# A change to a kernel

A Trainium2 kernel in raw Bass. Each change is traced through the code before it is run; then its result is given, and at the end why.

## The inputs

From the reference program:

~~~python
kernel_name = 'mk_conv_attn_hybrid_d2_conv_nchw128_r2_78ef41'
_drawn_inputs = setup_inputs
def setup_inputs(seed: int=0):
    np.random.seed(seed)
    _w = jnp.asarray
    def _rec_inputs():
        import jax
        import jax.numpy as jnp
        _gk = jax.random.key(seed)
        x = -0.0005207 + 1.001 * jax.random.normal(jax.random.fold_in(_gk, 1), (4, 64, 32, 32), jnp.float32)
        return x
    x = _rec_inputs()
    def _L0_conv_setup():
        import jax, jax.numpy as jnp
        import numpy as np
        B, C, H, W = (4, 64, 32, 32)
        MEDIA_C = 32
        key = jax.random.key(seed)
        ks = jax.random.split(key, 5)
        return {'x': jax.random.normal(ks[0], (B, C, H, W), dtype=jnp.float32), 'wq': jax.random.normal(ks[1], (MEDIA_C, C), dtype=jnp.float32) * (1.0 / np.sqrt(C)), 'wk': jax.random.normal(ks[2], (MEDIA_C, C), dtype=jnp.float32) * (1.0 / np.sqrt(C)), 'wv': jax.random.normal(ks[3], (MEDIA_C, C), dtype=jnp.float32) * (1.0 / np.sqrt(C)), 'wo': jax.random.normal(ks[4], (C, MEDIA_C), dtype=jnp.float32) * (1.0 / np.sqrt(MEDIA_C))}
    _L0_conv_all = _L0_conv_setup()
    _L0_conv_in = {k: v for k, v in _L0_conv_all.items() if k in ('wq', 'wk', 'wv', 'wo')}
    del _L0_conv_all
    def _L1_attn_setup():
        import jax, jax.numpy as jnp
        import numpy as np
        key = jax.random.key(seed)
        inputs = jax.random.normal(key, (4, 2048, 64), dtype=jnp.float32)
        return {'inputs': inputs}
    _L1_attn_all = _L1_attn_setup()
    _L1_attn_in = {k: v for k, v in _L1_attn_all.items() if k in ()}
    del _L1_attn_all
    def _L1_ffn_setup():
        import jax, jax.numpy as jnp
        import numpy as np
        B, N, D, C, E, K = (8, 4096, 64, 64, 8, 2)
        key = jax.random.key(seed)
        k0, k1, k2 = jax.random.split(key, 3)
        x = jax.random.normal(k0, (B, N, D), dtype=jnp.float32)
        router_w = jax.random.normal(k1, (D, E), dtype=jnp.float32) * 0.05
        router_b = jnp.zeros((E,), dtype=jnp.float32)
        expert_w = jax.random.normal(k2, (E, D, C), dtype=jnp.float32) * (1.0 / np.sqrt(D))
        expert_b = jnp.zeros((E, C), dtype=jnp.float32)
        return {'x': x, 'router_w': router_w, 'router_b': router_b, 'expert_w': expert_w, 'expert_b': expert_b}
    _L1_ffn_all = _L1_ffn_setup()
    _L1_ffn_in = {k: v for k, v in _L1_ffn_all.items() if k in ('router_w', 'router_b', 'expert_w', 'expert_b')}
    del _L1_ffn_all
    return {'x': x, 'L0_conv_wq': _L0_conv_in['wq'], 'L0_conv_wk': _L0_conv_in['wk'], 'L0_conv_wv': _L0_conv_in['wv'], 'L0_conv_wo': _L0_conv_in['wo'], 'L1_ffn_router_w': _L1_ffn_in['router_w'], 'L1_ffn_router_b': _L1_ffn_in['router_b'], 'L1_ffn_expert_w': _L1_ffn_in['expert_w'], 'L1_ffn_expert_b': _L1_ffn_in['expert_b']}
def setup_inputs(seed=0):
    import zlib
    import numpy as np
    out = dict(_drawn_inputs(seed))
    spreads = {'L1_ffn_router_b': (0.0, 0.1), 'L1_ffn_expert_b': (0.0, 0.274)}
    factors = {}
    for name, (base, spread) in spreads.items():
        noise = np.random.default_rng([zlib.crc32(name.encode()), seed]).standard_normal(out[name].shape)
        drawn = base * np.exp(spread * noise) if base else spread * noise
        out[name] = jnp.asarray(drawn.astype(out[name].dtype))
    for name, factor in factors.items():
        out[name] = (out[name] * factor).astype(out[name].dtype)
    return out
~~~

## The kernel

This version passes the check below. Parts that the changes do not touch are left out, as marked.

~~~python
from contextlib import ExitStack
import concourse.bass as bass
from concourse import mybir
ALU = mybir.AluOpType
ACT = mybir.ActivationFunctionType
AX = mybir.AxisListType
F32 = mybir.dt.float32
F32R = mybir.dt.float32r
F16 = mybir.dt.float16
P = 128
B, C, N, M, E = 4, 64, 1024, 32, 8
CHUNK = 512
T = N // P
EPS = 1e-5
ONE = M
ROW = 3 * M
ROOT_C = float(C) ** 0.5
SHIFT = float(C) / 2
RING = 3
ON_POOL = [0, 2]
ON_VECTOR = 3
SUM_ORDER = [1, 0, 3, 2]
MX_AT = [[], [0], [1, 2], [3], [4, 5], [6, 7], [], []]
FIRST = (["w3", "q", "k", "vx"] + [f"mx{i}" for i in range(T)] + ["mrow"] + [f"st{j}" for j in range(T)]
         + ["q+", "k+", "po", "vx+"])
BODY = []
LAST = []
for j in range(T):
    BODY += ["mrow"] * (j == 7) + [f"s{j}"] + [f"mx{i}" for i in MX_AT[j]] + ["yT-"] * (j == 5)
    LAST += [f"s{j}"]
for j in range(T):
    BODY += [f"st{j}"] + {5: ["wT"], 7: ["rt"]}.get(j, [])
BODY = [(name, n % RING) for n, name in enumerate(BODY)]
BODY += [("q+", 1), ("k+", 2), ("po", 0), ("e0", 1), ("e1", 0), ("vx+", 2), ("e3", 2), ("e2", 1)]
LAST += ["yT-", "wT", "rt", "e0", "e1", "e2", "e3"]
LAST = [(name, n % RING) for n, name in enumerate(LAST)]
FIRST = [(name, n % RING) for n, name in enumerate(FIRST)]
def chunk(h):
    return slice(h * CHUNK, (h + 1) * CHUNK)
def use(uses, name):
    return [n for n, _ in uses].index(name)
def last_use(uses, buf):
    return ([n for n, b in uses if b == buf] or [None])[-1]
def col(tile):
    return (tile % 2) * CHUNK + (tile // 2) * P
def build(nc, x, wq, wk, wv, wo, rw, rb, ew, eb, out):
    ctx = ExitStack()
    with ctx:
        def sb(name, shape, dt=F32):
            return ctx.enter_context(nc.sbuf_tensor(name, shape, dt))
        def sem(name):
            return ctx.enter_context(nc.semaphore(name))
        ident = sb("ident", [P, P])
# ... lines 54 to 56 left out
        minus_half = sb("minus_half", [P, T])
        shift = sb("shift", [P, 1])
        ramp = sb("ramp", [P, T, E])
# ... lines 60 to 67 left out
        e1 = sb("e1", [P, E * C], F32R)
        e2 = sb("e2", [P, E * C], F32R)
        r_in = sb("r_in", [P, E])
        r12 = sb("r12", [P, 2, E], F32R)
        rb_all = sb("rb_all", [P, E])
# ... lines 73 to 86 left out
        prob2 = sb("prob2", [P, 2, N])
        agg = sb("agg", [P, CHUNK])
        rinv1 = sb("rinv1", [P, T])
        tok1 = sb("tok1", [P, T, C])
# ... lines 91 to 96 left out
        zst = sb("zst", [P, N], F16)
        zsw = sb("zsw", [P, N], F16)
        rsum2 = sb("rsum2", [P, T])
        rinv2 = sb("rinv2", [P, T])
        att2 = sb("att2", [P, CHUNK])
        tok2 = sb("tok2", [P, T, C])
        odiv = sb("odiv", [P, T, C])
        stats2 = sb("stats2", [P, T, 6])
        sm2 = sb("sm2", [P, 7, T])
        cen2 = sb("cen2", [P, T, C])
        wdup = sb("wdup", [P, T, 2, C])
        wst = sb("wst", [P, N], F32R)
        lg_1 = sb("lg_1", [P, T, E])
        lg = sb("lg", [P, T, E])
        top8 = sb("top8", [P, T, E])
        cand = sb("cand", [P, 2, T, E])
        cand2 = sb("cand2", [P, T, E])
        landing = sb("landing", [P, 1])
        pick1 = sb("pick1", [P, T, E])
        pick2 = sb("pick2", [P, T, E])
        gm = sb("gm", [P, 7, T])
        gate = sb("gate", [P, 2 * T, E])
# ... lines 119 to 127 left out
        ring = ctx.enter_context(nc.psum_tensor("ring", [P, RING, 2, CHUNK], F32))
        acc1 = ctx.enter_context(nc.psum_tensor("acc1", [P, CHUNK], F32))
        acc2 = ctx.enter_context(nc.psum_tensor("acc2", [P, CHUNK], F32))
        s_fill = sem("ring_filled")
# ... lines 132 to 173 left out
        s_p2 = sem("probs2_ready")
        s_av2 = sem("att2_summed")
        s_att2 = sem("att2_ready")
        s_o = sem("att2_turned")
        s_oT = sem("att2_read")
        s_t2 = sem("rinv2_ready")
        s_tk2 = sem("tok2_ready")
        s_ln2 = sem("ln2_step")
        s_ve2 = sem("var2_ready")
        s_cen2 = sem("centered2_ready")
        s_rs2 = sem("rstd2_ready")
        s_wT = sem("w_transposed")
        s_w = sem("w_ready")
        s_wr = sem("w_rounded")
        s_ws = sem("w_split")
        s_lg1 = sem("logits_first_part")
        s_lg = sem("logits_ready")
        s_top = sem("top2_step")
        s_gap = sem("logit_gap_ready")
        s_eg = sem("gap_exp_ready")
        s_gate = sem("gates_ready")
        s_gT = sem("gates_turned")
        s_gt = sem("gates_transposed")
# ... lines 197 to 204 left out
        s_y = sem("y_ready")
        s_ob = sem("out_ready")
        s_out = sem("out_stored")
        s_ob_free = sem("ob_free")
        RELEASE = {"w3": (s_wts, 3, 3), "q": (s_qks, 2, 2), "k": (s_qks, 2, 4), "vx": (s_vx, 2, 2),
                   "q+": (s_qf, 1, 1), "k+": (s_kf, 1, 1), "vx+": (s_vx, 2, 4),
                   "mrow": (s_mrow, 2, 2), "po": (s_po, 1, 1),
                   "wT": (s_ws, 2, 2), "rt": (s_lg, 1, 1), "yT-": (s_ob, 1, 2)}
        RELEASE.update({f"mx{i}": (s_mx, T, i + 1) for i in range(T)})
        RELEASE.update({f"st{j}": (s_p1, T, j + 1) for j in range(T)})
        RELEASE.update({f"s{j}": (s_p2, T, j + 1) for j in range(T)})
        RELEASE.update({f"e{g}": (s_prod, T // 2, T // 2 + g + 1) for g in range(T // 2)})
        NEXT = {"q+", "k+", "vx+", "mrow", "po"} | {f"mx{i}" for i in range(T)} | {f"st{j}" for j in range(T)}
        def release(name, part, i):
            s, per, at = RELEASE[name]
            image = i + (part == "body" and name in NEXT) - (name == "yT-")
            return s, image * per + at
        def place(part, name, i):
            uses = {"first": FIRST, "body": BODY, "last": LAST}[part]
            idx = use(uses, name)
            k = uses[idx][1]
            before = last_use(uses[:idx], k)
            if part == "first":
                return k, idx, (before, "first", 0) if before else None
            if part == "body":
                before = (before, "body", i) if before else (last_use(BODY, k), "body", i - 1)
                return k, len(FIRST) + i * len(BODY) + idx, before
            before = (before, "last", B - 1) if before else (last_use(BODY, k), "body", B - 2)
            return k, len(FIRST) + (B - 1) * len(BODY) + idx, before
# ... lines 234 to 236 left out
            def then(self, instruction):
                self.n += 1
                instruction.then_inc(self.s, 1)
                self.engine.wait_ge(self.s, self.base + self.n)
            def end(self):
                assert self.n == self.per, (self.n, self.per)
# ... lines 243 to 280 left out
        def _(pool):
# ... lines 282 to 300 left out
            pool.wait_ge(s_pool, 3)
            pool.affine_select(out=tile_mask[:, :], in_=tile_mask[:, :], compare_op=ALU.is_ge, fill=0.0, base=E - 1,
                               pattern=[[E, T]], channel_multiplier=-1).then_inc(s_const, 1)
            def rstd(b, s_ve, s_rs, sm):
                pool.wait_ge(s_ve, b + 1)
                pool.tensor_tensor(sm[:, 3, :], sm[:, 2, :], minus_half[:, :], ALU.pow).then_inc(s_rs, 1)
            def split_x(b, slot):
                pool.wait_ge(s_xr, b + 2)
                first = xst[C:P, :]
                pool.tensor_tensor(first, slot, first.bitcast(F32), ALU.subtract).then_inc(s_xs, 1)
                pool.wait_ge(s_xs, b + 2)
            def split_q(b):
# ... lines 313 to 328 left out
            def residual(b, tree):
                tree.then(pool.tensor_tensor(yres[:, :, :], ysum[:, :, :], tok2[:, :, :], ALU.add))
                pool.wait_ge(s_gbs, b + 2)
                pool.tensor_tensor(y[:, :, :], yres[:, :, :], ybias[:, :, :], ALU.add).then_inc(s_y, 1)
# ... lines 333 to 350 left out
                residual(i, tree)
                tree.end()
            b = B - 1
            rstd(b, s_ve2, s_rs2, sm2)
            for n, g in enumerate(ON_POOL):
                pool.wait_ge(s_prod, (T // 2) * (b + 1) + g + 1)
                pool.tensor_tensor(half[:, :, :, :], prod[:, g, 0:E // 2], prod[:, g, E // 2:E], ALU.add).then_inc(s_half, 1)
                pool.wait_ge(s_half, (T // 2) * (b + 1) + n + 1)
                pool.tensor_tensor(quart[:, :, :, :], half[:, 0:E // 4], half[:, E // 4:E // 2], ALU.add).then_inc(s_tree, 1)
                pool.wait_ge(s_tree, b * (2 * (T // 2) + 1) + n + 1)
                pool.tensor_tensor(ysum[:, 2 * g:2 * g + 2, :], quart[:, 0], quart[:, 1], ALU.add).then_inc(s_tail, 1)
                pool.wait_ge(s_tail, n + 1)
        @block.tensor
        def _(pe):
            def take(part, name, i):
                k, _, before = place(part, name, i)
                if before:
                    pe.wait_ge(*release(*before))
                return ring[:, k]
            def flat(buf):
                return buf.rearrange("p a n -> p (a n)")
# ... lines 372 to 415 left out
            def weigh(acc, stationary, prob, j, s_p, s_sum, b):
                pe.wait_ge(s_p, T * b + j + 1)
                for h in range(2):
                    mm = pe.matmul(acc[h * C:(h + 1) * C, :], stationary[:, j, :], prob[:, j % 2, h * CHUNK:(h + 1) * CHUNK],
                                   start=(j == 0), stop=(j == T - 1))
                if j == T - 1:
                    mm.then_inc(s_sum, 1)
# ... lines 423 to 430 left out
            def u_transposed(b):
                pe.wait_ge(s_gbs, b + 1)
                pe.wait_ge(s_uh, b + 1)
                pe.wait_ge(s_u, b + 1)
                for which, bank in ((1, acc2), (0, acc1)):
                    for tile in range(T):
                        c = col(tile)
                        mm = pe.transpose(bank[:, :].bitcast(F16)[:, c:c + P],
                                          uhl[:, tile, which:which + 2, :].rearrange("p a c -> p (a c)"), ident_h[:, :])
                    mm.then_inc(s_uT, 1)
            def scores2(part, i, b, j):
                buf = take(part, f"s{j}", i)
                if j == 0:
                    pe.wait_ge(s_z, 2 * (b + 1))
                z = zst[:, col(j):col(j) + P]
                for h in range(2):
                    pe.matmul(buf[:, h, :], z, zst[:, h * CHUNK:(h + 1) * CHUNK], start=True, stop=False)
                    mm = pe.matmul(buf[:, h, :], z, zsw[:, h * CHUNK:(h + 1) * CHUNK], start=False, stop=True)
                mm.then_inc(s_fill, 1)
            y_flat = y[:, :, :].rearrange("p t c -> p (t c)")
            def back_transposed(part, i, name, src, s_src, value):
                buf = take(part, name, i)
                pe.wait_ge(s_src, value)
                for t in range(4):
                    mm = pe.transpose(buf[:, 0, t * P:(t + 1) * P], src[:, t * P:(t + 1) * P], ident[:, :])
                mm.then_inc(s_fill, 1)
            def att2_transposed(b):
                pe.wait_ge(s_att2, b + 1)
                for t in range(4):
                    mm = pe.transpose(acc2[:, t * P:(t + 1) * P], att2[:, t * P:(t + 1) * P], ident[:, :])
                mm.then_inc(s_o, 1)
            def w_transposed(part, i, b):
                buf = take(part, "wT", i)
                for h in range(2):
                    pe.wait_ge(s_w, 2 * b + h + 1)
                    for tile in range(h, T, 2):
                        c = col(tile)
                        mm = pe.transpose(flat(buf)[:, c:c + P], wdup[:, tile].rearrange("p a c -> p (a c)"), ident[:, :])
                    mm.then_inc(s_fill if h else s_wT, 1)
            def route(part, i, b):
                buf = take(part, "rt", i)
                pe.wait_ge(s_ws, 2 * (b + 1))
                for tile in range(T):
                    toks = wst[:, col(tile):col(tile) + P]
                    mm = pe.matmul(buf[:, 0, tile * 2 * E:(tile + 1) * 2 * E], toks, r12[:, :, :].rearrange("p a e -> p (a e)"),
                                   start=True, stop=True)
                mm.then_inc(s_fill, 1)
            def experts(part, i, b, g):
                buf = take(part, f"e{g}", i)
                for h in range(2):
                    toks = wst[:, col(2 * g + h):col(2 * g + h) + P]
                    pe.matmul(buf[:, h, :], toks, e1[:, :], start=True, stop=False)
                    mm = pe.matmul(buf[:, h, :], toks, e2[:, :], start=False, stop=True)
                mm.then_inc(s_fill, 1)
            def gates_transposed(b):
                pe.wait_ge(s_oT, b + 1)
                pe.wait_ge(s_gate, b + 1)
                pe.transpose(acc2[:, 0:P], gate[:, :, :].rearrange("p t e -> p (t e)"), ident[:, :]).then_inc(s_gT, 1)
# ... lines 489 to 492 left out
            def keep_clock(n):
                for _ in range(n):
                    pe.matmul(acc1[:, :], filler[:, 0:P], filler[:, :], start=True, stop=True)
# ... lines 496 to 564 left out
                u_transposed(i + 1)
                experts("body", i, i, 2)
            b = B - 1
            for j in range(T):
                scores2("last", b, b, j)
                if j:
                    weigh(acc2, u, prob2, j - 1, s_p2, s_av2, b)
            weigh(acc2, u, prob2, T - 1, s_p2, s_av2, b)
            att2_transposed(b)
            back_transposed("last", b, "yT-", y_flat, s_y, b + 1)
            keep_clock(26)
            w_transposed("last", b, b)
            keep_clock(4)
            route("last", b, b)
            experts("last", b, b, 0)
            experts("last", b, b, 1)
            experts("last", b, b, 2)
            keep_clock(8)
            gates_transposed(b)
            keep_clock(5)
            experts("last", b, b, 3)
            pe.wait_ge(s_tk2, B)
            pe.wait_ge(s_gt, B)
            for t in SUM_ORDER:
                part_sum = (acc1, acc2)[t // 2][:, t % 2 * P:(t % 2 + 1) * P]
# ... lines 590 to 606 left out
        def _(act):
            def filled(part, name, i):
                k, n, _ = place(part, name, i)
                act.wait_ge(s_fill, n + 1)
                return ring[:, k]
            def flat(buf):
                return buf.rearrange("p a n -> p (a n)")
            def round_x(slot):
                act.activation(xst[:, :], slot, ACT.Copy).then_inc(s_xr, 1)
# ... lines 616 to 633 left out
            def exp2(part, i, j):
                act.activation(prob2[:, j % 2, :], flat(filled(part, f"s{j}", i)), ACT.Exp, bias=shift[:, :],
                               accum_out=rsum2[:, j:j + 1]).then_inc(s_p2, 1)
            def copy_sums(dst, src, s_sum, b, s_ready):
                act.wait_ge(s_sum, b + 1)
                act.activation(dst, src, ACT.Copy).then_inc(s_ready, 1)
            def copy_high(b):
                act.wait_ge(s_un, b + 1)
                act.activation(uhl[:, :, 2, :], u[:, :, :], ACT.Copy).then_inc(s_uh, 1)
            def stack_swapped(b):
                act.wait_ge(s_uT, 2 * b + 1)
                act.activation(zsw[:, :], acc2[:, :].bitcast(F16), ACT.Copy).then_inc(s_z, 1)
            def round_w(part, i, b):
                k, used, _ = place(part, "wT", i)
                for h in range(2):
                    if h:
                        act.wait_ge(s_fill, used + 1)
                    else:
                        act.wait_ge(s_wT, b + 1)
                    act.activation(wst[:, h * CHUNK:(h + 1) * CHUNK], ring[:, k, h, :], ACT.Copy).then_inc(s_wr, 1)
            def gap_exp(b):
                act.wait_ge(s_gap, b + 1)
                act.activation(gm[:, 3, :], gm[:, 2, :], ACT.Exp).then_inc(s_eg, 1)
            def copy_gates(b):
                act.wait_ge(s_gT, b + 1)
                act.activation(gate_t[:, :], acc2[0:T * E, 0:P], ACT.Copy).then_inc(s_gt, 1)
            def result(part, name, i, image):
                buf = filled(part, name, i)
                act.wait_ge(s_ob_free, image + 1)
                act.activation(ob[:, :], buf[:, 0, :], ACT.Copy).then_inc(s_ob, 1)
# ... lines 664 to 720 left out
                copy_high(i + 1)
                stack_swapped(i + 1)
            b = B - 1
            for j in range(T):
                exp2("last", b, j)
            copy_sums(att2[:, :], acc2[:, :], s_av2, b, s_att2)
            result("last", "yT-", b, b)
            round_w("last", b, b)
            gap_exp(b)
            copy_gates(b)
            act.wait_ge(s_ob_free, B + 1)
            for half_sum in range(2):
                act.wait_ge(s_yT, 2 * (half_sum + 1))
                cols = slice(half_sum * CHUNK // 2, (half_sum + 1) * CHUNK // 2)
                act.activation(ob[:, cols], (acc1, acc2)[half_sum][:, 0:CHUNK // 2], ACT.Copy).then_inc(s_ob, 1)
        @block.vector
        def _(dve):
            def filled(part, name, i):
                k, n, _ = place(part, name, i)
                dve.wait_ge(s_fill, n + 1)
                return ring[:, k]
            def flat(buf):
                return buf.rearrange("p a n -> p (a n)")
            def wide(a, n):
                return a.unsqueeze(2).to_broadcast([P, T, n])
            def row_max(part, i, tile):
                dve.tensor_reduce(rowmax[:, tile:tile + 1], flat(filled(part, f"mx{tile}", i)), AX.X, ALU.max).then_inc(s_mx, 1)
            def negate_max(b):
                dve.wait_ge(s_mx, T * (b + 1))
                hi = nmax[:, :, ROW:ROW + 1]
                rm = rowmax[:, :].unsqueeze(2)
                dve.tensor_scalar(hi, rm, -1.0, None, ALU.mult).then_inc(s_nm, 1)
                dve.wait_ge(s_nm, 2 * b + 1)
                dve.scalar_tensor_tensor(out=nmax[:, :, ROW + 1:ROW + 2], in0=rm, scalar=-1.0, in1=hi.bitcast(F32),
                                         op0=ALU.mult, op1=ALU.subtract).then_inc(s_nm, 1)
# ... lines 756 to 758 left out
            def tokens1(part, i, b):
# ... lines 760 to 764 left out
                dve.tensor_tensor(tdiv[:, :, :].rearrange("p (a t) c -> p a t c", a=2), po[:, :, :, 0:C],
                                  r4.to_broadcast([P, 2, 4, C]), ALU.mult).then_inc(s_po, 1)
                dve.wait_ge(s_po, b + 1)
                dve.wait_ge(s_vx, 2 * b + 2)
                dve.tensor_tensor(tok1[:, :, :], tdiv[:, :, :], xt[:, :, :], ALU.add).then_inc(s_tk1, 1)
            def norm_stats(tok, s_tok, stats, sm, cen, s_ln, s_ve, s_cen, b):
                dve.wait_ge(s_tok, b + 1)
                ln = Steps(dve, s_ln, 3, b)
                for tile in range(T):
                    last = dve.bn_stats(stats[:, tile, :], tok[:, tile, :])
                ln.then(last)
                mean_e, var_e, mean_o, var_o = (stats[:, :, k] for k in (1, 2, 4, 5))
                dve.tensor_tensor(sm[:, 0, :], mean_e, mean_o, ALU.subtract)
                dve.scalar_tensor_tensor(out=sm[:, 4, :], in0=var_e, scalar=C * EPS, in1=var_o, op0=ALU.add, op1=ALU.add)
                ln.then(dve.tensor_tensor(sm[:, 1, :], mean_e, mean_o, ALU.add))
                dve.scalar_tensor_tensor(out=sm[:, 5, :], in0=sm[:, 0, :], scalar=C / 4.0, in1=sm[:, 0, :],
                                         op0=ALU.mult, op1=ALU.mult)
                ln.then(dve.tensor_scalar(sm[:, 6, :], sm[:, 1, :], -ROOT_C / 2, None, ALU.mult))
                ln.end()
                dve.tensor_tensor(sm[:, 2, :], sm[:, 4, :], sm[:, 5, :], ALU.add).then_inc(s_ve, 1)
                dve.scalar_tensor_tensor(out=cen[:, :, :], in0=tok[:, :, :], scalar=ROOT_C, in1=wide(sm[:, 6, :], C),
                                         op0=ALU.mult, op1=ALU.add).then_inc(s_cen, 1)
            def normalize1(b):
                dve.wait_ge(s_cen1, b + 1)
                dve.wait_ge(s_rs1, b + 1)
                dve.tensor_tensor(u[:, :, :], cen1[:, :, :], wide(sm1[:, 3, :], C), ALU.mult).then_inc(s_un, 1)
                dve.wait_ge(s_un, b + 1)
                dve.tensor_copy(uhl[:, :, 0, :], u[:, :, :]).then_inc(s_uh1, 1)
                dve.wait_ge(s_uh1, b + 1)
                dve.tensor_tensor(uhl[:, :, 1, :], u[:, :, :], uhl[:, :, 0, :], ALU.subtract).then_inc(s_u, 1)
# ... lines 795 to 797 left out
            def tokens2(b):
                dve.wait_ge(s_p2, T * (b + 1))
                dve.reciprocal(rinv2[:, :], rsum2[:, :]).then_inc(s_t2, 1)
                dve.wait_ge(s_t2, b + 1)
                dve.wait_ge(s_o, b + 1)
                dve.tensor_tensor(odiv[:, :, :], acc2[:, :].rearrange("p (t c) -> p t c", c=C), wide(rinv2[:, :], C),
                                  ALU.mult).then_inc(s_oT, 1)
                dve.wait_ge(s_oT, b + 1)
                dve.wait_ge(s_y, b + 1)
                dve.tensor_tensor(tok2[:, :, :], odiv[:, :, :], tok1[:, :, :], ALU.add).then_inc(s_tk2, 1)
            def normalize2(b):
                dve.wait_ge(s_cen2, b + 1)
                dve.wait_ge(s_rs2, b + 1)
                for h in range(2):
                    tiles = slice(h, T, 2)
                    shape = [P, T // 2, 2, C]
                    dve.tensor_tensor(wdup[:, tiles, :, :], cen2[:, tiles, :].unsqueeze(2).to_broadcast(shape),
                                      sm2[:, 3, tiles].unsqueeze(2).unsqueeze(3).to_broadcast(shape), ALU.mult).then_inc(s_w, 1)
            def split_w(part, i, b):
                k, _, _ = place(part, "wT", i)
                for h in range(2):
                    dve.wait_ge(s_wr, 2 * b + h + 1)
                    lo = wst[C:P, h * CHUNK:(h + 1) * CHUNK]
                    dve.tensor_tensor(lo, ring[C:P, k, h, :], lo.bitcast(F32), ALU.subtract).then_inc(s_ws, 1)
            def top2(part, i, b):
                buf = filled(part, "rt", i)
                parts = buf[:, 0, 0:2 * T * E].rearrange("p (t a e) -> p t a e", a=2, e=E)
                dve.tensor_tensor(lg_1[:, :, :], parts[:, :, 0, :],
                                  rb_all[:, :].unsqueeze(1).to_broadcast([P, T, E]), ALU.add).then_inc(s_lg1, 1)
                dve.wait_ge(s_lg1, b + 1)
                dve.tensor_tensor(lg[:, :, :], parts[:, :, 1, :], lg_1[:, :, :], ALU.add).then_inc(s_lg, 1)
                dve.wait_ge(s_lg, b + 1)
                top = Steps(dve, s_top, 9, b)
                dve.tensor_copy(landing[:, :], lg[:, 0, 0:1])
                for tile in range(T):
                    last = dve.max(top8[:, tile, :], lg[:, tile, :])
                top.then(last)
                dve.tensor_tensor(gm[:, 2, :], top8[:, :, 1], top8[:, :, 0], ALU.subtract).then_inc(s_gap, 1)
                both = lg[:, :, :].unsqueeze(1).to_broadcast([P, 2, T, E])
                top.then(dve.tensor_tensor(cand[:, :, :, :], both, top8[:, :, 0:2].rearrange("p t n -> p n t").unsqueeze(3)
                                           .to_broadcast([P, 2, T, E]), ALU.is_equal))
                top.then(dve.tensor_tensor(cand[:, :, :, :], cand[:, :, :, :],
                                           ramp[:, :, :].unsqueeze(1).to_broadcast([P, 2, T, E]), ALU.mult))
                top.then(dve.tensor_reduce(gm[:, 0, :], cand[:, 0, :, :], AX.X, ALU.max))
                top.then(dve.tensor_tensor(pick1[:, :, :], cand[:, 0, :, :], wide(gm[:, 0, :], E), ALU.is_equal))
                dve.scalar_tensor_tensor(out=cand2[:, :, :], in0=pick1[:, :, :], scalar=-2.0 * E, in1=cand[:, 1, :, :],
                                         op0=ALU.mult, op1=ALU.add)
                dve.wait_ge(s_eg, b + 1)
                top.then(dve.tensor_scalar(gm[:, 4, :], gm[:, 3, :], 1.0, None, ALU.add))
                dve.tensor_reduce(gm[:, 1, :], cand2[:, :, :], AX.X, ALU.max)
                top.then(dve.reciprocal(gm[:, 5, :], gm[:, 4, :]))
                dve.tensor_tensor(pick2[:, :, :], cand2[:, :, :], wide(gm[:, 1, :], E), ALU.is_equal)
                top.then(dve.tensor_tensor(gm[:, 6, :], gm[:, 3, :], gm[:, 5, :], ALU.mult))
                dve.tensor_tensor(pick2[:, :, :], pick2[:, :, :], wide(gm[:, 6, :], E), ALU.mult)
                top.then(dve.tensor_tensor(pick1[:, :, :], pick1[:, :, :], wide(gm[:, 5, :], E), ALU.mult))
                top.end()
                dve.tensor_tensor(gate[:, 0:T, :], pick1[:, :, :], pick2[:, :, :], ALU.add).then_inc(s_gate, 1)
            def weigh_experts(part, i, b, g):
                buf = filled(part, f"e{g}", i)
                if g == 0:
                    dve.wait_ge(s_gate, b + 1)
                dve.wait_ge(s_half, (T // 2) * b + g + 1)
                gates = gate[:, 2 * g:2 * g + 2, :].unsqueeze(3).to_broadcast([P, 2, E, C])
                dve.tensor_tensor(prod[:, g].rearrange("p e h c -> p h e c"), buf.rearrange("p h (e c) -> p h e c", c=C),
                                  gates, ALU.mult).then_inc(s_prod, 1)
# ... lines 863 to 923 left out
                weigh_experts("body", i, i, 2)
                weigh_experts("body", i, i, 3)
            b = B - 1
            tokens2(b)
            norm_stats(tok2, s_tk2, stats2, sm2, cen2, s_ln2, s_ve2, s_cen2, b)
            normalize2(b)
            split_w("last", b, b)
            top2("last", b, b)
            for g in range(T // 2):
                weigh_experts("last", b, b, g)
            t = ON_VECTOR
            dve.wait_ge(s_prod, (T // 2) * B + t + 1)
            dve.tensor_reduce(ysum[:, 2 * t:2 * t + 2, :], prod[:, t].rearrange("p e h c -> p h c e"), AX.X,
                              ALU.add).then_inc(s_tail_v, 1)
_INS = ["x", "L0_conv_wq", "L0_conv_wk", "L0_conv_wv", "L0_conv_wo", "L1_ffn_router_w", "L1_ffn_router_b",
        "L1_ffn_expert_w", "L1_ffn_expert_b"]
def kernel(**inputs):
# ... lines 941 to 946 left out
    for name in _INS:
        a = _np.ascontiguousarray(inputs[name])
        arrays[f"in_{name}"] = a
        args.append(nc.dram_tensor(f"in_{name}", a.shape, _mybir.dt.from_np(a.dtype), kind="ExternalInput").ap())
    shape = inputs["x"].shape
    args.append(nc.dram_tensor("out_0", shape, _mybir.dt.float32, kind="ExternalOutput").ap())
# ... lines 953 to 955 left out
~~~

## The check

Each version is built for the chip and then run in the instruction-level simulator with its race detector on. The run must end, and the outputs must be finite and agree with the reference within bounds. A version can fail by a data race, a semaphore race, a deadlock, NaN or inf, wrong values, a read of memory that it has not written, or a refusal by the build. The simulator fills memory that was never written with NaN and refuses most reads of bytes that still belong to an earlier tile.

## Change 1, to the kernel above

~~~diff
--- before.py
+++ after.py
@@ -24,19 +24,25 @@
 FIRST = (["w3", "q", "k", "vx"] + [f"mx{i}" for i in range(T)] + ["mrow"] + [f"st{j}" for j in range(T)]
          + ["q+", "k+", "po", "vx+"])
 BODY = []
-LAST = []
+PARTS = [(j, None) for j in range(T // 2)] + [(j, a) for a in range(2) for j in range(T // 2, T)]
+LAST = [f"s{n}" for n in range(len(PARTS))]
 for j in range(T):
     BODY += ["mrow"] * (j == 7) + [f"s{j}"] + [f"mx{i}" for i in MX_AT[j]] + ["yT-"] * (j == 5)
-    LAST += [f"s{j}"]
 for j in range(T):
     BODY += [f"st{j}"] + {5: ["wT"], 7: ["rt"]}.get(j, [])
 BODY = [(name, n % RING) for n, name in enumerate(BODY)]
 BODY += [("q+", 1), ("k+", 2), ("po", 0), ("e0", 1), ("e1", 0), ("vx+", 2), ("e3", 2), ("e2", 1)]
-LAST += ["yT-", "wT", "rt", "e0", "e1", "e2", "e3"]
 LAST = [(name, n % RING) for n, name in enumerate(LAST)]
+LAST += [("yT-", 0), ("wT", 1), ("e0", 0), ("e1", 1), ("rt2", 2), ("e2", 2), ("e3", 0)]
 FIRST = [(name, n % RING) for n, name in enumerate(FIRST)]
 def chunk(h):
     return slice(h * CHUNK, (h + 1) * CHUNK)
+def half_cols(buf, a):
+    return buf.rearrange("p (h n) -> p h n", h=2)[:, :, a * CHUNK // 2:(a + 1) * CHUNK // 2]
+def half_tiles(a):
+    return slice(a * T // 2, (a + 1) * T // 2)
+def by_chunk(bank):
+    return bank.rearrange("p (h n) -> p h n", h=2)
 def use(uses, name):
     return [n for n, _ in uses].index(name)
 def last_use(uses, buf):
@@ -97,6 +103,7 @@
         zst = sb("zst", [P, N], F16)
         zsw = sb("zsw", [P, N], F16)
         rsum2 = sb("rsum2", [P, T])
+        rsum_half = sb("rsum_half", [P, 2, T // 2])
         rinv2 = sb("rinv2", [P, T])
         att2 = sb("att2", [P, CHUNK])
         tok2 = sb("tok2", [P, T, C])
@@ -176,6 +183,8 @@
         s_att2 = sem("att2_ready")
         s_o = sem("att2_turned")
         s_oT = sem("att2_read")
+        s_rsum = sem("last_sums_ready")
+        s_rt = sem("routed")
         s_t2 = sem("rinv2_ready")
         s_tk2 = sem("tok2_ready")
         s_ln2 = sem("ln2_step")
@@ -209,10 +218,10 @@
         RELEASE = {"w3": (s_wts, 3, 3), "q": (s_qks, 2, 2), "k": (s_qks, 2, 4), "vx": (s_vx, 2, 2),
                    "q+": (s_qf, 1, 1), "k+": (s_kf, 1, 1), "vx+": (s_vx, 2, 4),
                    "mrow": (s_mrow, 2, 2), "po": (s_po, 1, 1),
-                   "wT": (s_ws, 2, 2), "rt": (s_lg, 1, 1), "yT-": (s_ob, 1, 2)}
+                   "wT": (s_ws, 2, 2), "rt": (s_lg, 1, 1), "rt2": (s_lg, 1, 2), "yT-": (s_ob, 1, 2)}
         RELEASE.update({f"mx{i}": (s_mx, T, i + 1) for i in range(T)})
         RELEASE.update({f"st{j}": (s_p1, T, j + 1) for j in range(T)})
-        RELEASE.update({f"s{j}": (s_p2, T, j + 1) for j in range(T)})
+        RELEASE.update({f"s{n}": (s_p2, T, n + 1) for n in range(len(PARTS))})
         RELEASE.update({f"e{g}": (s_prod, T // 2, T // 2 + g + 1) for g in range(T // 2)})
         NEXT = {"q+", "k+", "vx+", "mrow", "po"} | {f"mx{i}" for i in range(T)} | {f"st{j}" for j in range(T)}
         def release(name, part, i):
@@ -301,9 +310,9 @@
             pool.wait_ge(s_pool, 3)
             pool.affine_select(out=tile_mask[:, :], in_=tile_mask[:, :], compare_op=ALU.is_ge, fill=0.0, base=E - 1,
                                pattern=[[E, T]], channel_multiplier=-1).then_inc(s_const, 1)
-            def rstd(b, s_ve, s_rs, sm):
+            def rstd(b, s_ve, s_rs, sm, tiles=slice(0, T)):
                 pool.wait_ge(s_ve, b + 1)
-                pool.tensor_tensor(sm[:, 3, :], sm[:, 2, :], minus_half[:, :], ALU.pow).then_inc(s_rs, 1)
+                pool.tensor_tensor(sm[:, 3, tiles], sm[:, 2, tiles], minus_half[:, tiles], ALU.pow).then_inc(s_rs, 1)
             def split_x(b, slot):
                 pool.wait_ge(s_xr, b + 2)
                 first = xst[C:P, :]
@@ -351,7 +360,8 @@
                 residual(i, tree)
                 tree.end()
             b = B - 1
-            rstd(b, s_ve2, s_rs2, sm2)
+            for a in range(2):
+                rstd(b + a, s_ve2, s_rs2, sm2, half_tiles(a))
             for n, g in enumerate(ON_POOL):
                 pool.wait_ge(s_prod, (T // 2) * (b + 1) + g + 1)
                 pool.tensor_tensor(half[:, :, :, :], prod[:, g, 0:E // 2], prod[:, g, E // 2:E], ALU.add).then_inc(s_half, 1)
@@ -565,25 +575,73 @@
                 u_transposed(i + 1)
                 experts("body", i, i, 2)
             b = B - 1
-            for j in range(T):
-                scores2("last", b, b, j)
-                if j:
-                    weigh(acc2, u, prob2, j - 1, s_p2, s_av2, b)
-            weigh(acc2, u, prob2, T - 1, s_p2, s_av2, b)
-            att2_transposed(b)
+            def scores2_part(n):
+                j, a = PARTS[n]
+                if a is None:
+                    scores2("last", b, b, j)
+                    return
+                buf = take("last", f"s{n}", b)
+                z = zst[:, col(j):col(j) + P]
+                for h in range(2):
+                    lo = h * CHUNK + a * CHUNK // 2
+                    to = buf[:, 0, h * CHUNK // 2:(h + 1) * CHUNK // 2]
+                    pe.matmul(to, z, zst[:, lo:lo + CHUNK // 2], start=True, stop=False)
+                    mm = pe.matmul(to, z, zsw[:, lo:lo + CHUNK // 2], start=False, stop=True)
+                mm.then_inc(s_fill, 1)
+            def weigh_part(n):
+                j, part_a = PARTS[n]
+                pe.wait_ge(s_p2, T * b + n + 1)
+                for a in range(2) if part_a is None else (part_a,):
+                    for h in range(2):
+                        lo = h * CHUNK + a * CHUNK // 2
+                        mm = pe.matmul((acc2, acc1)[a][h * C:(h + 1) * C, 0:CHUNK // 2], u[:, j, :],
+                                       prob2[:, n % 2, lo:lo + CHUNK // 2], start=(j == 0), stop=(j == T - 1))
+                if j == T - 1:
+                    mm.then_inc(s_av2, 1)
+            def att2_turned(a):
+                pe.wait_ge(s_att2, b + a + 1)
+                for t in (2 * a, 2 * a + 1):
+                    to = CHUNK // 2 + t % 2 * P
+                    mm = pe.transpose((acc2, acc1)[a][:, to:to + P], att2[:, t * P:(t + 1) * P], ident[:, :])
+                mm.then_inc(s_o, 1)
+            def w_turned(a):
+                buf = take("last", "wT", b) if a == 0 else ring[:, place("last", "wT", b)[0]]
+                pe.wait_ge(s_w, 2 * b + a + 1)
+                for tile in range(a * T // 2, (a + 1) * T // 2):
+                    to = tile % 2 * CHUNK // 2 + tile // 2 % 2 * P
+                    mm = pe.transpose(buf[:, a, to:to + P], wdup[:, tile].rearrange("p a c -> p (a c)"), ident[:, :])
+                mm.then_inc(s_fill if a else s_wT, 1)
+            def route_half(a):
+                buf = take("last", "rt2", b) if a == 0 else ring[:, place("last", "rt2", b)[0]]
+                pe.wait_ge(s_ws, 2 * b + a + 1)
+                for tile in range(a * T // 2, (a + 1) * T // 2):
+                    mm = pe.matmul(buf[:, a, tile * 2 * E:(tile + 1) * 2 * E], wst[:, col(tile):col(tile) + P],
+                                   r12[:, :, :].rearrange("p a e -> p (a e)"), start=True, stop=True)
+                mm.then_inc(s_fill if a else s_rt, 1)
+            for n in range(len(PARTS)):
+                scores2_part(n)
+                if n:
+                    weigh_part(n - 1)
+                if n == T + 1:
+                    att2_turned(0)
+            weigh_part(len(PARTS) - 1)
+            att2_turned(1)
             back_transposed("last", b, "yT-", y_flat, s_y, b + 1)
-            keep_clock(26)
-            w_transposed("last", b, b)
+            pe.wait_ge(s_oT, b + 2)
             keep_clock(4)
-            route("last", b, b)
+            w_turned(0)
+            keep_clock(4)
+            route_half(0)
+            keep_clock(4)
+            w_turned(1)
             experts("last", b, b, 0)
             experts("last", b, b, 1)
+            route_half(1)
+            keep_clock(10)
             experts("last", b, b, 2)
-            keep_clock(8)
-            gates_transposed(b)
-            keep_clock(5)
             experts("last", b, b, 3)
-            pe.wait_ge(s_tk2, B)
+            pe.wait_ge(s_tk2, b + 2)
+            gates_transposed(b + 1)
             pe.wait_ge(s_gt, B)
             for t in SUM_ORDER:
                 part_sum = (acc1, acc2)[t // 2][:, t % 2 * P:(t % 2 + 1) * P]
@@ -651,9 +709,9 @@
                     else:
                         act.wait_ge(s_wT, b + 1)
                     act.activation(wst[:, h * CHUNK:(h + 1) * CHUNK], ring[:, k, h, :], ACT.Copy).then_inc(s_wr, 1)
-            def gap_exp(b):
+            def gap_exp(b, tiles=slice(0, T)):
                 act.wait_ge(s_gap, b + 1)
-                act.activation(gm[:, 3, :], gm[:, 2, :], ACT.Exp).then_inc(s_eg, 1)
+                act.activation(gm[:, 3, tiles], gm[:, 2, tiles], ACT.Exp).then_inc(s_eg, 1)
             def copy_gates(b):
                 act.wait_ge(s_gT, b + 1)
                 act.activation(gate_t[:, :], acc2[0:T * E, 0:P], ACT.Copy).then_inc(s_gt, 1)
@@ -721,12 +779,31 @@
                 copy_high(i + 1)
                 stack_swapped(i + 1)
             b = B - 1
-            for j in range(T):
-                exp2("last", b, j)
-            copy_sums(att2[:, :], acc2[:, :], s_av2, b, s_att2)
+            def att2_copied(a):
+                cols = slice(a * CHUNK // 2, (a + 1) * CHUNK // 2)
+                copy_sums(att2[:, cols], (acc2, acc1)[a][:, 0:CHUNK // 2], s_av2, b + a, s_att2)
+            def round_half(a):
+                k, used, _ = place("last", "wT", b)
+                if a:
+                    act.wait_ge(s_fill, used + 1)
+                else:
+                    act.wait_ge(s_wT, b + 1)
+                act.activation(half_cols(wst[:, :], a), by_chunk(ring[:, k, a, :]), ACT.Copy).then_inc(s_wr, 1)
+            for n, (j, a) in enumerate(PARTS):
+                if a is None:
+                    exp2("last", b, j)
+                else:
+                    buf = filled("last", f"s{n}", b)
+                    act.activation(half_cols(prob2[:, n % 2, :], a), by_chunk(buf[:, 0, :]), ACT.Exp, bias=shift[:, :],
+                                   accum_out=rsum_half[:, a, j - T // 2:j - T // 2 + 1]).then_inc(s_p2, 1)
+                if n == T:
+                    att2_copied(0)
+            att2_copied(1)
             result("last", "yT-", b, b)
-            round_w("last", b, b)
-            gap_exp(b)
+            round_half(0)
+            gap_exp(b, half_tiles(0))
+            round_half(1)
+            gap_exp(b + 1, half_tiles(1))
             copy_gates(b)
             act.wait_ge(s_ob_free, B + 1)
             for half_sum in range(2):
@@ -742,7 +819,7 @@
             def flat(buf):
                 return buf.rearrange("p a n -> p (a n)")
             def wide(a, n):
-                return a.unsqueeze(2).to_broadcast([P, T, n])
+                return a.unsqueeze(2).to_broadcast([P, a.shape[-1], n])
             def row_max(part, i, tile):
                 dve.tensor_reduce(rowmax[:, tile:tile + 1], flat(filled(part, f"mx{tile}", i)), AX.X, ALU.max).then_inc(s_mx, 1)
             def negate_max(b):
@@ -767,22 +844,22 @@
                 dve.wait_ge(s_po, b + 1)
                 dve.wait_ge(s_vx, 2 * b + 2)
                 dve.tensor_tensor(tok1[:, :, :], tdiv[:, :, :], xt[:, :, :], ALU.add).then_inc(s_tk1, 1)
-            def norm_stats(tok, s_tok, stats, sm, cen, s_ln, s_ve, s_cen, b):
+            def norm_stats(tok, s_tok, stats, sm, cen, s_ln, s_ve, s_cen, b, tiles=slice(0, T)):
                 dve.wait_ge(s_tok, b + 1)
                 ln = Steps(dve, s_ln, 3, b)
-                for tile in range(T):
+                for tile in range(tiles.start, tiles.stop):
                     last = dve.bn_stats(stats[:, tile, :], tok[:, tile, :])
                 ln.then(last)
-                mean_e, var_e, mean_o, var_o = (stats[:, :, k] for k in (1, 2, 4, 5))
-                dve.tensor_tensor(sm[:, 0, :], mean_e, mean_o, ALU.subtract)
-                dve.scalar_tensor_tensor(out=sm[:, 4, :], in0=var_e, scalar=C * EPS, in1=var_o, op0=ALU.add, op1=ALU.add)
-                ln.then(dve.tensor_tensor(sm[:, 1, :], mean_e, mean_o, ALU.add))
-                dve.scalar_tensor_tensor(out=sm[:, 5, :], in0=sm[:, 0, :], scalar=C / 4.0, in1=sm[:, 0, :],
-                                         op0=ALU.mult, op1=ALU.mult)
-                ln.then(dve.tensor_scalar(sm[:, 6, :], sm[:, 1, :], -ROOT_C / 2, None, ALU.mult))
+                mean_e, var_e, mean_o, var_o = (stats[:, tiles, k] for k in (1, 2, 4, 5))
+                diff, total, scaled, vars_sum, diff_sq, shift_by = (sm[:, k, tiles] for k in (0, 1, 2, 4, 5, 6))
+                dve.tensor_tensor(diff, mean_e, mean_o, ALU.subtract)
+                dve.scalar_tensor_tensor(out=vars_sum, in0=var_e, scalar=C * EPS, in1=var_o, op0=ALU.add, op1=ALU.add)
+                ln.then(dve.tensor_tensor(total, mean_e, mean_o, ALU.add))
+                dve.scalar_tensor_tensor(out=diff_sq, in0=diff, scalar=C / 4.0, in1=diff, op0=ALU.mult, op1=ALU.mult)
+                ln.then(dve.tensor_scalar(shift_by, total, -ROOT_C / 2, None, ALU.mult))
                 ln.end()
-                dve.tensor_tensor(sm[:, 2, :], sm[:, 4, :], sm[:, 5, :], ALU.add).then_inc(s_ve, 1)
-                dve.scalar_tensor_tensor(out=cen[:, :, :], in0=tok[:, :, :], scalar=ROOT_C, in1=wide(sm[:, 6, :], C),
+                dve.tensor_tensor(scaled, vars_sum, diff_sq, ALU.add).then_inc(s_ve, 1)
+                dve.scalar_tensor_tensor(out=cen[:, tiles, :], in0=tok[:, tiles, :], scalar=ROOT_C, in1=wide(shift_by, C),
                                          op0=ALU.mult, op1=ALU.add).then_inc(s_cen, 1)
             def normalize1(b):
                 dve.wait_ge(s_cen1, b + 1)
@@ -820,38 +897,44 @@
                     lo = wst[C:P, h * CHUNK:(h + 1) * CHUNK]
                     dve.tensor_tensor(lo, ring[C:P, k, h, :], lo.bitcast(F32), ALU.subtract).then_inc(s_ws, 1)
             def top2(part, i, b):
-                buf = filled(part, "rt", i)
-                parts = buf[:, 0, 0:2 * T * E].rearrange("p (t a e) -> p t a e", a=2, e=E)
-                dve.tensor_tensor(lg_1[:, :, :], parts[:, :, 0, :],
-                                  rb_all[:, :].unsqueeze(1).to_broadcast([P, T, E]), ALU.add).then_inc(s_lg1, 1)
+                choose(b, filled(part, "rt", i)[:, 0, :], slice(0, T))
+            def choose(b, bank, tiles, meanwhile=None):
+                n = tiles.stop - tiles.start
+                parts = bank[:, tiles.start * 2 * E:tiles.stop * 2 * E].rearrange("p (t a e) -> p t a e", a=2, e=E)
+                dve.tensor_tensor(lg_1[:, tiles, :], parts[:, :, 0, :],
+                                  rb_all[:, :].unsqueeze(1).to_broadcast([P, n, E]), ALU.add).then_inc(s_lg1, 1)
                 dve.wait_ge(s_lg1, b + 1)
-                dve.tensor_tensor(lg[:, :, :], parts[:, :, 1, :], lg_1[:, :, :], ALU.add).then_inc(s_lg, 1)
+                dve.tensor_tensor(lg[:, tiles, :], parts[:, :, 1, :], lg_1[:, tiles, :], ALU.add).then_inc(s_lg, 1)
                 dve.wait_ge(s_lg, b + 1)
                 top = Steps(dve, s_top, 9, b)
-                dve.tensor_copy(landing[:, :], lg[:, 0, 0:1])
-                for tile in range(T):
+                dve.tensor_copy(landing[:, :], lg[:, tiles.start, 0:1])
+                for tile in range(tiles.start, tiles.stop):
                     last = dve.max(top8[:, tile, :], lg[:, tile, :])
                 top.then(last)
-                dve.tensor_tensor(gm[:, 2, :], top8[:, :, 1], top8[:, :, 0], ALU.subtract).then_inc(s_gap, 1)
-                both = lg[:, :, :].unsqueeze(1).to_broadcast([P, 2, T, E])
-                top.then(dve.tensor_tensor(cand[:, :, :, :], both, top8[:, :, 0:2].rearrange("p t n -> p n t").unsqueeze(3)
-                                           .to_broadcast([P, 2, T, E]), ALU.is_equal))
-                top.then(dve.tensor_tensor(cand[:, :, :, :], cand[:, :, :, :],
-                                           ramp[:, :, :].unsqueeze(1).to_broadcast([P, 2, T, E]), ALU.mult))
-                top.then(dve.tensor_reduce(gm[:, 0, :], cand[:, 0, :, :], AX.X, ALU.max))
-                top.then(dve.tensor_tensor(pick1[:, :, :], cand[:, 0, :, :], wide(gm[:, 0, :], E), ALU.is_equal))
-                dve.scalar_tensor_tensor(out=cand2[:, :, :], in0=pick1[:, :, :], scalar=-2.0 * E, in1=cand[:, 1, :, :],
-                                         op0=ALU.mult, op1=ALU.add)
+                largest, second, gap, gap_exp, norm, gate1, gate2 = (gm[:, k, tiles] for k in range(7))
+                p1, p2 = pick1[:, tiles, :], pick2[:, tiles, :]
+                c1, c2 = cand[:, 0, tiles, :], cand2[:, tiles, :]
+                dve.tensor_tensor(gap, top8[:, tiles, 1], top8[:, tiles, 0], ALU.subtract).then_inc(s_gap, 1)
+                both = lg[:, tiles, :].unsqueeze(1).to_broadcast([P, 2, n, E])
+                top.then(dve.tensor_tensor(cand[:, :, tiles, :], both, top8[:, tiles, 0:2].rearrange("p t n -> p n t")
+                                           .unsqueeze(3).to_broadcast([P, 2, n, E]), ALU.is_equal))
+                top.then(dve.tensor_tensor(cand[:, :, tiles, :], cand[:, :, tiles, :],
+                                           ramp[:, tiles, :].unsqueeze(1).to_broadcast([P, 2, n, E]), ALU.mult))
+                if meanwhile:
+                    meanwhile()
+                top.then(dve.tensor_reduce(largest, c1, AX.X, ALU.max))
+                top.then(dve.tensor_tensor(p1, c1, wide(largest, E), ALU.is_equal))
+                dve.scalar_tensor_tensor(out=c2, in0=p1, scalar=-2.0 * E, in1=cand[:, 1, tiles, :], op0=ALU.mult, op1=ALU.add)
                 dve.wait_ge(s_eg, b + 1)
-                top.then(dve.tensor_scalar(gm[:, 4, :], gm[:, 3, :], 1.0, None, ALU.add))
-                dve.tensor_reduce(gm[:, 1, :], cand2[:, :, :], AX.X, ALU.max)
-                top.then(dve.reciprocal(gm[:, 5, :], gm[:, 4, :]))
-                dve.tensor_tensor(pick2[:, :, :], cand2[:, :, :], wide(gm[:, 1, :], E), ALU.is_equal)
-                top.then(dve.tensor_tensor(gm[:, 6, :], gm[:, 3, :], gm[:, 5, :], ALU.mult))
-                dve.tensor_tensor(pick2[:, :, :], pick2[:, :, :], wide(gm[:, 6, :], E), ALU.mult)
-                top.then(dve.tensor_tensor(pick1[:, :, :], pick1[:, :, :], wide(gm[:, 5, :], E), ALU.mult))
+                top.then(dve.tensor_scalar(norm, gap_exp, 1.0, None, ALU.add))
+                dve.tensor_reduce(second, c2, AX.X, ALU.max)
+                top.then(dve.reciprocal(gate1, norm))
+                dve.tensor_tensor(p2, c2, wide(second, E), ALU.is_equal)
+                top.then(dve.tensor_tensor(gate2, gap_exp, gate1, ALU.mult))
+                dve.tensor_tensor(p2, p2, wide(gate2, E), ALU.mult)
+                top.then(dve.tensor_tensor(p1, p1, wide(gate1, E), ALU.mult))
                 top.end()
-                dve.tensor_tensor(gate[:, 0:T, :], pick1[:, :, :], pick2[:, :, :], ALU.add).then_inc(s_gate, 1)
+                dve.tensor_tensor(gate[:, tiles, :], p1, p2, ALU.add).then_inc(s_gate, 1)
             def weigh_experts(part, i, b, g):
                 buf = filled(part, f"e{g}", i)
                 if g == 0:
@@ -924,13 +1007,55 @@
                 weigh_experts("body", i, i, 2)
                 weigh_experts("body", i, i, 3)
             b = B - 1
-            tokens2(b)
-            norm_stats(tok2, s_tk2, stats2, sm2, cen2, s_ln2, s_ve2, s_cen2, b)
-            normalize2(b)
-            split_w("last", b, b)
-            top2("last", b, b)
-            for g in range(T // 2):
-                weigh_experts("last", b, b, g)
+            def tokens2_half(a):
+                tiles = half_tiles(a)
+                if a == 0:
+                    dve.wait_ge(s_p2, T * b + T // 2)
+                else:
+                    dve.wait_ge(s_p2, T * b + len(PARTS))
+                    dve.tensor_tensor(rsum2[:, tiles], rsum_half[:, 0, :], rsum_half[:, 1, :], ALU.add).then_inc(s_rsum, 1)
+                    dve.wait_ge(s_rsum, 1)
+                dve.reciprocal(rinv2[:, tiles], rsum2[:, tiles]).then_inc(s_t2, 1)
+                dve.wait_ge(s_t2, b + a + 1)
+                dve.wait_ge(s_o, b + a + 1)
+                dve.tensor_tensor(odiv[:, tiles, :], (acc2, acc1)[a][:, CHUNK // 2:CHUNK].rearrange("p (t c) -> p t c", c=C),
+                                  wide(rinv2[:, tiles], C), ALU.mult).then_inc(s_oT, 1)
+                dve.wait_ge(s_oT, b + a + 1)
+                dve.wait_ge(s_y, b + 1)
+                dve.tensor_tensor(tok2[:, tiles, :], odiv[:, tiles, :], tok1[:, tiles, :], ALU.add).then_inc(s_tk2, 1)
+            def stats_half(a):
+                norm_stats(tok2, s_tk2, stats2, sm2, cen2, s_ln2, s_ve2, s_cen2, b + a, half_tiles(a))
+            def normalize2_half(a):
+                dve.wait_ge(s_cen2, b + a + 1)
+                dve.wait_ge(s_rs2, b + a + 1)
+                tiles, shape = half_tiles(a), [P, T // 2, 2, C]
+                dve.tensor_tensor(wdup[:, tiles, :, :], cen2[:, tiles, :].unsqueeze(2).to_broadcast(shape),
+                                  sm2[:, 3, tiles].unsqueeze(2).unsqueeze(3).to_broadcast(shape), ALU.mult).then_inc(s_w, 1)
+            def split_w_half(a):
+                k, _, _ = place("last", "wT", b)
+                dve.wait_ge(s_wr, 2 * b + a + 1)
+                lo = half_cols(wst[C:P, :], a)
+                dve.tensor_tensor(lo, by_chunk(ring[C:P, k, a, :]), lo.bitcast(F32), ALU.subtract).then_inc(s_ws, 1)
+            def choose_half(a, meanwhile=None):
+                k, used, _ = place("last", "rt2", b)
+                if a:
+                    dve.wait_ge(s_fill, used + 1)
+                else:
+                    dve.wait_ge(s_rt, 1)
+                choose(b + a, ring[:, k, a, :], half_tiles(a), meanwhile)
+            tokens2_half(0)
+            stats_half(0)
+            tokens2_half(1)
+            normalize2_half(0)
+            stats_half(1)
+            split_w_half(0)
+            choose_half(0, lambda: normalize2_half(1))
+            weigh_experts("last", b, b, 0)
+            split_w_half(1)
+            choose_half(1, lambda: weigh_experts("last", b, b, 1))
+            dve.wait_ge(s_gate, b + 2)
+            weigh_experts("last", b, b, 2)
+            weigh_experts("last", b, b, 3)
             t = ON_VECTOR
             dve.wait_ge(s_prod, (T // 2) * B + t + 1)
             dve.tensor_reduce(ysum[:, 2 * t:2 * t + 2, :], prod[:, t].rearrange("p e h c -> p h c e"), AX.X,
~~~

### Trace

**Step 1. The hunks in order.**
- Tables: `PARTS` gets 4 + 8 = 12 entries. `LAST` becomes s0..s11 with buffers n%3, then yT-/0, wT/1, e0/0, e1/1, rt2/2, e2/2, e3/0. `half_cols`, `half_tiles` and `by_chunk` are new.
- `rsum_half` (32 bytes per partition) and the semaphores `s_rsum`, `s_rt` are new.
- `RELEASE` gains rt2 and s8..s11.
- Pool: `rstd` takes tiles and runs twice in the tail.
- PE tail: scores and weighing by parts, acc1 as second accumulator, turning and routing by halves, `gates_transposed(b + 1)` at the end.
- ACT tail: half exps, two sum copies, two roundings, two gap exps.
- DVE: `wide`, `norm_stats` and `choose` take tiles; the tail runs by halves.

**Step 2. Does the fill count match PE order?** `place` gives fill number len(FIRST) + 3·len(BODY) + idx. PE increments `s_fill` for s0..s11, then yT-. `w_turned(0)` raises `s_wT`, `route_half(0)` raises `s_rt`, and `w_turned(1)` raises `s_fill`. After those come e0, e1, `route_half(1)`, e2, e3. That is LAST's order exactly, with one fill per name.

**Step 3. Ring reuse, b = 3.**
- s0/s1/s2 wait on the body's e1/e2/e3.
- s3 waits on s0 (`s_p2` ≥ 25), and s11 on s8 (33).
- yT- (buffer 0) waits on s9, 34; wT on s10, 35; rt2 on s11, 36. `s_p2` ends at 24 + 12 = 36.
- e0 waits on yT-: image b-1 = 2, so `s_ob` ≥ 4, as `result` gives.
- e1 waits on wT: `s_ws` ≥ 8, both splits.
- e2 waits on rt2: `s_lg` ≥ 3 + 2 = 5, the second `choose`.
- e3 waits on e0: `s_prod` ≥ 12 + 5 = 17.

Every count is reachable and every previous reader is covered.

**Step 4. Scores and prob2.** For n = 4, (4, 0): the h = 0 group takes bank columns 0:256 and the h = 1 group 256:512. The second `start=True` clears bits over the bank, but the first group is already stopped, and clearing leaves data intact, as the Trainium skill's PSUM page states. Exp writes `half_cols(prob2[:, 0, :], 0)`, columns 0:256 and 512:768; `weigh_part(4)` reads lo = 0 and 512. For n = 11, (7, 1), both use slot 1, lo = 256 and 768. Could exp n+2 overwrite slot n%2 too early? PE issues `weigh_part(n)` before scores n+2, and its matmuls complete in order, so fill n+2 proves the read is over.

**Step 5. Accumulators.** Parts 0..3 feed both acc2 and acc1; parts 4..7 finish acc2, 8..11 finish acc1. The two h groups lie in different quadrants, so neither start disturbs the other. Is acc1 free at the first weigh? Its prior writer is `u_transposed`, and its reader `stack_u` is left out; scores wait `s_z` ≥ 8, the pair of stack copies, before any weigh. `s_av2` reaches 4 at n = 7 and 5 at n = 11, matching `b + a + 1`. At n = 9 `att2_turned(0)` writes acc2 256:512 after `s_att2` ≥ 4, so ACT's read has ended. DVE reads it while PE works in acc1, another bank. `keep_clock` writes acc1 only after `pe.wait_ge(s_oT, b + 2)` = 5, the second odiv read. `gates_transposed(4)` writes acc2 after `s_oT` ≥ 5 and `s_gate` ≥ 5. No collision remains here.

**Step 6. Tile mapping.** t = 2a, 2a+1 covers tiles 4a..4a+3, and odiv takes columns 256:512 of the matching bank. Row sums: tiles 0..3 come from `exp2` into `rsum2`, complete at `s_p2` ≥ 28. Tiles 4..7 are two halves in `rsum_half`, added after 36 with `s_rsum` waited. All eight columns of `rsum_half` are written by n = 4..11. For w, tile 5 (a = 1) lands at 256 + 0; `round_half(1)` moves it to 512 + 256 = 768, and col(5) = 512 + 2·128 = 768. Correct.

**Step 7. Does the tail deadlock?**
- ACT exp 8, then `att2_copied(0)`, which needs `weigh_part(7)`, issued before scores 9. PE blocks at n = 9 on `s_att2`, which ACT supplies without fill 9.
- DVE `tokens2_half(1)` needs 36 and `s_o` ≥ 5, both produced before PE blocks on `s_oT` ≥ 5.
- `normalize2_half(0)` needs Pool's first `rstd`; Pool runs both before waiting on `s_prod`.
- PE `w_turned(0)`, ACT `round_half(0)`, DVE `split_w_half(0)`, PE `route_half(0)`, DVE `choose_half(0)`. Its callback `normalize2_half(1)` precedes the `s_eg` wait and lets PE do `w_turned(1)` and e0. ACT does `gap_exp(3)`, then `round_half(1)`.
- DVE weighs e0, then splits half 1 (`s_ws` 8). PE does e1, then `route_half(1)`. `choose_half(1)` weighs e1 inside, then takes `gap_exp(4)`.
- e2 follows `s_lg` 5, e3 follows 17, and `copy_gates` follows the last transpose.

The chain runs through.

**Step 8. Step counts.** `choose` calls `top.then` for max, equal, ramp, largest, p1, norm, gate1, gate2, p1·gate1: 9 against 9, base 27 then 36. `norm_stats` calls it 3 times. The unwaited producers c2, second and p2 each precede a waited step on the same engine before their consumer. On DVE, `weigh_experts` g = 1 has no gate wait of its own, yet g = 0 already waited `s_gate` ≥ 4; g = 2 follows `dve.wait_ge(s_gate, b + 2)`.

**Step 9. wst between halves.** `split_w_half(1)` touches 256:512 and 768:1024. e0 reads cols 0 and 512, e1 reads 128 and 640: disjoint. They are also ordered, since the split follows e0's fill and e1 waits `s_ws` ≥ 8. `round_half(1)` follows fill of wT, hence `route_half(0)`.

**Step 10. Operands.** GpSimd touches only SBUF. Each DVE op has at most one PSUM input, and both inputs of the split start at partition 64. `wide` broadcasts to `a.shape[-1]`, which is 4 for half slices and 8 for old callers. The exp's `accum_out` now goes with a [P, 2, 256] pattern; the Trainium skill says the accumulator sums along the free dim, so one [P, 1] sum over 512 values is expected. Two more semaphores and 32 bytes are small. `tok2` is rewritten only after `s_y` ≥ 4, so Pool's residual read is done.

**Step 11. Weighing.** No fault was met. The riskiest new access is acc1 as accumulator and turning bank next to `keep_clock`, closed by `pe.wait_ge(s_oT, b + 2)` on one side and the `s_z` wait on the other. Residual doubt lies in the left-out final projection and `stack_u`, and in the 3-D accumulated exp. The forecast is a pass.

Verdict before the run: it passes the check (chance of passing: 85 in 100).

### Result

The version passed the check.

## Why change 1 passed

A near version deadlocked:

~~~text
DeadlockException: Deadlock detected!
simulate(): machine quiescent with 45 timeline(s) still parked — deadlock:
  core 0 I-1018: parked on SemWait { wait: SyncWait { sync_type: semaphore, id: 162, ant_name: Some("w_split"), wait_mode: sem_ge_imm, wait_value: Some(8), wait_reg: None }, receive_overhead_ns: 29 }
  core 0 I-1036: parked on DeviceAc
~~~

From that version to this one:

~~~diff
--- before.py
+++ after.py
@@ -33,6 +33,6 @@
 BODY = [(name, n % RING) for n, name in enumerate(BODY)]
 BODY += [("q+", 1), ("k+", 2), ("po", 0), ("e0", 1), ("e1", 0), ("vx+", 2), ("e3", 2), ("e2", 1)]
-LAST += ["yT-", "wT", "rt2", "e0", "e1", "e2", "e3"]
 LAST = [(name, n % RING) for n, name in enumerate(LAST)]
+LAST += [("yT-", 0), ("wT", 1), ("e0", 0), ("e1", 1), ("rt2", 2), ("e2", 2), ("e3", 0)]
 FIRST = [(name, n % RING) for n, name in enumerate(FIRST)]
 def chunk(h):
~~~

The easiest break is the list order in `LAST`. `place` turns a name's index into the fill count its reader waits for, while PE raises `s_fill` in its own issue order: yT-, wT, e0, e1, rt2, e2, e3. The line `LAST += [("yT-", 0), ("wT", 1), ("e0", 0), ("e1", 1), ("rt2", 2), ("e2", 2), ("e3", 0)]` makes the two agree.

The near version listed rt2 before e0 and e1. With n % 3 every buffer came out the same (rt2 2, e0 0, e1 1); only the indices differed: rt2 14, e0 15, e1 16, against 14, 15, 16 for e0, e1, rt2 here. So `weigh_experts` for e0 waited for the fill that PE makes with e1. PE's e1 first takes wT's buffer, whose release is `s_ws` ≥ 3·2 + 2 = 8. The eighth increment comes from `split_w_half(1)`, which DVE issues after that weighing. The cycle closes, and the message shows a wait on `w_split` for 8; I-1018 is likely PE's e1. Here e0's reader waits for e0's own fill, so DVE goes on to the split. The rule, that list index must equal fill order, comes from the code.

The trace in hindsight. Step 2 decided it: it set PE's issue order against `LAST` and found "LAST's order exactly", and that agreement is just what the near version broke. Step 7 then walked the same chain, "DVE weighs e0, then splits half 1", and step 3 had the 8 for e1; recounted, 3·2 + 2 = 8. Step 5 leaned on the left-out `stack_u` for acc1, and step 11 left the final projection open. The pass settles those doubts, and the 3-D accumulated exp, for the simulator's run only; no run on a chip is shown.

To carry over. When a change splits or reorders work whose waits are computed from a use list, match each name's index to the producer's issue order, even where the buffers stay the same, and follow any wait that lands on a later fill for a cycle.
